# A change to a kernel

A Trainium2 kernel in raw Bass. Each change is traced through the code before it is run; then its result is given, and at the end why.

## The inputs

The reference program's inputs, by name, type and shape:

~~~text
x: float32 [6250, 256]
src: int32 [106250]
dst: int32 [106250]
L0_gnn_W_gcn: float32 [256, 64]
L0_gnn_b_gcn: float32 [64]
L0_gnn_W_out: float32 [64, 256]
L0_gnn_b_out: float32 [256]
L0_mix_w_qkv: float32 [256, 768]
L0_mix_b_qkv: float32 [768]
L0_mix_kln_g: float32 [32]
L0_mix_kln_b: float32 [32]
L0_mix_vln_g: float32 [32]
L0_mix_vln_b: float32 [32]
L0_mix_w1: float32 [256, 256]
L0_mix_b1: float32 [256]
L0_mix_w2: float32 [256, 256]
L0_mix_b2: float32 [256]
L0_ffn_Wr: float32 [256, 8]
L0_ffn_br: float32 [8]
L0_ffn_W1: float32 [8, 256, 256]
L0_ffn_b1: float32 [8, 256]
L0_ffn_g1: float32 [8, 256]
L0_ffn_be1: float32 [8, 256]
L0_ffn_m1: float32 [8, 256]
L0_ffn_v1: float32 [8, 256]
L0_ffn_W2: float32 [8, 256, 256]
L0_ffn_b2: float32 [8, 256]
L0_ffn_g2: float32 [8, 256]
L0_ffn_be2: float32 [8, 256]
L0_ffn_m2: float32 [8, 256]
L0_ffn_v2: float32 [8, 256]
L0_ffn_Wo: float32 [8, 256, 256]
L0_ffn_bo: float32 [8, 256]
L1_gnn_W: float32 [256, 256]
L1_gnn_att_src: float32 [8, 32]
L1_gnn_att_dst: float32 [8, 32]
L1_gnn_bias: float32 [256]
L1_mix_w_qkv: float32 [256, 1536]
L1_mix_w_out: float32 [512, 256]
L1_mix_b_out: float32 [256]
L1_ffn_W_gat: float32 [256, 16]
L1_ffn_att_src: float32 [4, 4]
L1_ffn_att_dst: float32 [4, 4]
L1_ffn_b_gat: float32 [16]
L1_ffn_ln_gamma: float32 [16]
L1_ffn_ln_beta: float32 [16]
L1_ffn_W1: float32 [4, 256, 512]
L1_ffn_b1: float32 [4, 512]
L1_ffn_W2: float32 [4, 512, 256]
L1_ffn_b2: float32 [4, 256]
L1_ffn_edge_index: int32 [2, 131072]
~~~

## The kernel

This version passes the check below. Parts that the changes do not touch are left out, as marked.

~~~python
import math
from contextlib import ExitStack
import concourse.bass as bass
from concourse import mybir
F32 = mybir.dt.float32
BF16 = mybir.dt.bfloat16
I32 = mybir.dt.int32
U32 = mybir.dt.uint32
ALU = mybir.AluOpType
ACT = mybir.ActivationFunctionType
AXX = mybir.AxisListType.X
ENG = mybir.EngineType
# ... lines 13 to 18 left out
TPI = 7
ITER = W // TPI
# ... lines 21 to 104 left out
class Norm:
# ... lines 106 to 120 left out
    def statistics(self, v, i):
        for j in range(TPI):
            self.tile_statistics(v, i, j)
        self.aggregate(v, i)
    def tile_statistics(self, v, i, j):
        v.bn_stats(self.stats[:, j], xtile(self.R, TPI * i + j)).then_inc(self.s_stat, 1)
    def aggregate(self, v, i):
        v.wait_ge(self.s_stat, TPI * i + TPI)
        v.sem_inc(self.s_seen, 1)
        for j in range(TPI):
            v.bn_aggr(self.mv[:, j], self.stats[:, j]).then_inc(self.s_mv, 1)
        v.wait_ge(self.s_mv, TPI * i + TPI)
        v.tensor_scalar(self.var[:, :], self.mv[:, :, 1], LN_EPS, None, ALU.add).then_inc(self.s_var, 1)
    def normalise(self, v, i):
        R = self.R
        v.wait_ge(self.s_std, i + 1)
        v.reciprocal(self.rstd[:, :], self.std[:, :]).then_inc(self.s_rstd, 1)
        v.wait_ge(self.s_rstd, i + 1)
        v.wait_ge(self.s_tp, TPI * i)
        for j in range(TPI):
            v.tensor_scalar(self.xn[:, j], xtile(R, TPI * i + j), self.mv[:, j, 0:1], self.rstd[:, j:j + 1],
                            ALU.subtract, ALU.mult).then_inc(self.s_xn, 1)
# ... lines 143 to 193 left out
class Prelude:
# ... lines 195 to 207 left out
    def store(cls, R, lo, n):
        return R.XT[:, :, :].rearrange("p c n -> p (c n)")[:, lo:lo + n]
    @classmethod
    def weights(cls, R):
        return cls.store(R, 0, C * cls.KV).rearrange("p (c n) -> p c n", c=C)
# ... lines 213 to 216 left out
        at = C * self.KV
# ... lines 218 to 277 left out
    def sync(self, s):
# ... lines 279 to 284 left out
        for n in range(W):
# ... lines 286 to 296 left out
            elif 0 <= k - len(loads) < TPI:
# ... lines 298 to 313 left out
    def tensor(self, t):
        R = self.R
        def edges(q):
            b = q % self.ROWS
            t.wait_ge(self.s_hot, q + 1)
            t.wait_ge(self.s_rows[b], 16 * GROUP * (q // self.ROWS + 1))
            if q >= 2:
                t.wait_ge(self.s_acc, GROUP * (q - 1))
            for u in range(GROUP):
                for k in range(PARTS):
                    mm = t.matmul(self.pe[:, q % 2, u * GCOL:(u + 1) * GCOL], self.hot[:, q % self.HOTS, :, u],
                                  self.rows[:, b, u, k * GCOL:(k + 1) * GCOL], start=(k == 0), stop=(k == PARTS - 1))
            mm.then_inc(self.s_sum, 1)
# ... lines 327 to 344 left out
        for n in range(W + self.LAG):
# ... lines 346 to 349 left out
            for q in self.share(n) if n < W else ():
                edges(q)
        for q in self.late(0):
            edges(q)
# ... lines 354 to 358 left out
        for q in self.late(1):
            edges(q)
# ... lines 361 to 370 left out
        for q in self.late(2):
            edges(q)
# ... lines 373 to 382 left out
        for q in self.late(3):
            edges(q)
    def scalar(self, a):
# ... lines 386 to 407 left out
        for n in range(W + 1):
# ... lines 409 to 412 left out
            if n < W:
                a.activation(R.X[:, n, :], R.X[:, n, :], ACT.Identity, bias=R.less[:, n:n + 1],
                             scale=R.more[:, n:n + 1]).then_inc(self.s_node, 1)
    def vector(self, v):
# ... lines 417 to 427 left out
        def add_edges(q):
            aws = placed(v, columns_of(acc, self.windows(ENG.DVE, q)))
            one_hot(q + self.HOTS - 1)
            v.wait_ge(self.s_sum, q + 1)
            for u, aw in enumerate(aws):
                if GROUP * q + u:
                    v.wait_ge(self.s_acc, GROUP * q + u)
                v.tensor_tensor(aw, aw, self.pe[:, q % 2, u * GCOL:(u + 1) * GCOL], ALU.add).then_inc(self.s_acc, 1)
# ... lines 436 to 478 left out
        for n in range(W + 1):
# ... lines 480 to 483 left out
            for q in self.share(n) if n < W else ():
                add_edges(q)
# ... lines 486 to 492 left out
        for q in self.late(0):
            add_edges(q)
# ... lines 495 to 509 left out
        for q in self.late(1):
            add_edges(q)
# ... lines 512 to 517 left out
        for q in self.late(2):
            add_edges(q)
# ... lines 520 to 523 left out
        for q in self.late(3):
            add_edges(q)
class Front:
# ... lines 527 to 545 left out
        at = C * Prelude.KV
# ... lines 547 to 726 left out
    def scalar(self, a):
# ... lines 728 to 745 left out
        def normalise(i, j):
            if i >= ITER:
                return
            n = TPI * i + j
            a.wait_ge(nm.s_rstd, i + 1)
            if i:
                a.wait_ge(nm.s_tp, n - TPI + 1)
            a.activation(nm.xn[:, j], R.X[:, n, :], ACT.Identity, bias=R.less[:, n:n + 1],
                         scale=nm.rstd[:, j:j + 1]).then_inc(nm.s_xn, 1)
# ... lines 755 to 777 left out
        for j in range(TPI):
            normalise(0, j)
        for n in range(W):
# ... lines 781 to 790 left out
            if j >= 2:
                normalise(i + 1, j - 2)
            if j == TPI - 1:
                normalise(i + 1, j - 1)
                normalise(i + 1, j)
# ... lines 796 to 802 left out
    def vector(self, v):
# ... lines 804 to 820 left out
        def rates(i):
# ... lines 822 to 824 left out
            st.then(v.tensor_scalar(R.more[:, TPI * i:TPI * (i + 1)], nm.rstd[:, :], 1.0, None, ALU.add))
# ... lines 826 to 1005 left out
class RouterSort:
# ... lines 1007 to 1027 left out
    def span(cls, u):
        if u < cls.UNIT1:
            lo = cls.PIECE * (u - 1)
            return max(lo, 0), max(min(lo + cls.PIECE, cls.FIRST), 0)
        k, part = divmod(u - cls.UNIT1, 3)
        lo = cls.FIRST + sum(cls.FREE + n for n in range(1, k + 1))
        if part == 0:
            return lo, lo + k + 1
        lo += k + 1 + (part - 1) * (cls.FREE // 2)
        return lo, lo + cls.FREE // 2
    @classmethod
    def turns(cls, u):
        return u is not None and cls.UNIT1 <= u < cls.COUNT0 and (u - cls.UNIT1) % 3 < 2
    @classmethod
    def rounds(cls, u):
        return sum(cls.turns(k) for k in range(u))
    @classmethod
    def where(cls, s, u):
        return (s + cls.rounds(u + 1)) % 2
# ... lines 1047 to 1060 left out
        for b in range(4):
            k = 4 * half + b
            mm = t.transpose(bank[:, b * P:(b + 1) * P], src[:, k * P:(k + 1) * P], self.R.ident[:, :])
        return mm
    def tensor_total(self, t, bank):
        t.wait_ge(self.s_cnt, W)
        return t.matmul(bank[:, 0:W], self.R.ones[:, :], self.cnt[:, :], start=True, stop=True)
    def turned(self, u, half):
        return self.key[self.where(self.span(u)[0], u)][:, half * FB // 2:(half + 1) * FB // 2]
    def compare(self, v, st, s, u):
        k, b = self.SUB[s]
        d = 1 << (b if b < self.FREE else b - self.FREE)
        src = self.key[self.where(s, u)][:, :].rearrange("p (n two d) -> p n two d", two=2, d=d)
        dst = self.key[self.where(s + 1, u)][:, :].rearrange("p (n two d) -> p n two d", two=2, d=d)
        v.tensor_tensor(dst[:, :, 0, :], src[:, :, 0, :], src[:, :, 1, :], ALU.min).then_inc(self.s_step, 1)
        st.n += 1
        st.then(v.tensor_tensor(dst[:, :, 1, :], src[:, :, 0, :], src[:, :, 1, :], ALU.max))
    def flip(self, v, st, k, tile):
        if k < self.FREE - 1:
            x = tile[:, :].rearrange("p (n q d) -> p n (q d)", q=4, d=1 << k)[:, :, 1 << k:3 << k]
            st.then(v.tensor_scalar(x, x, -1.0, None, ALU.mult))
        elif k == self.FREE - 1:
            for half in range(2):
                x = tile[:, half * FB // 2:(half + 1) * FB // 2]
                c = 8 if half else 0
                st.then(v.tensor_scalar(x, x, self.sign[:, c:c + 1], None, ALU.mult))
        else:
            c = k - self.FREE + 1
            st.then(v.tensor_scalar(tile[:, :], tile[:, :], self.sign[:, c:c + 1], None, ALU.mult))
    def build(self, v, st):
        v.wait_ge(self.s_part, 1)
        st.then(v.tensor_scalar(self.gray[:, 0:1], self.part[:, :], 1, None, ALU.arith_shift_right))
        st.then(v.tensor_tensor(self.gray[:, 1:2], self.gray[:, 0:1], self.part[:, :], ALU.bitwise_xor))
        st.then(v.tensor_scalar(self.bits[:, 0:1], self.part[:, :], 1, None, ALU.bitwise_and))
        for c in range(1, 8):
            st.then(v.tensor_scalar(self.bits[:, c:c + 1], self.gray[:, 1:2], c - 1, 1, ALU.arith_shift_right,
                                    ALU.bitwise_and))
        st.then(v.tensor_scalar(self.sign[:, 0:8], self.bits[:, :], -2.0, 1.0, ALU.mult, ALU.add))
        st.then(v.tensor_scalar(self.sign[:, 8:9], self.sign[:, 0:1], -1.0, None, ALU.mult))
        v.wait_ge(self.s_rec, 32)
        key = self.key[0][:, :].bitcast(I32)
        high = self.key[1][:, :].bitcast(I32)
        st.then(v.tensor_scalar(high, high, SPAN - 1, KEY0 >> SBITS, ALU.min, ALU.add))
        st.then(v.tensor_scalar(high, high, SBITS, None, ALU.logical_shift_left))
        st.then(v.tensor_scalar(key, key, SPAN - 1, None, ALU.min))
        st.then(v.tensor_tensor(key, key, high, ALU.bitwise_or))
        x = self.key[0][:, :].rearrange("p (n two d) -> p n two d", two=2, d=2)[:, :, 1, :]
        st.then(v.tensor_scalar(x, x, -1.0, None, ALU.mult))
    def quarter(self, u, part, lo, hi):
        at, of = (max(part - 2, 0), 2) if self.turns(u) else (part, 4)
        if self.turns(u) and part < 2:
            return range(0)
        return range(lo + (hi - lo) * at // of, lo + (hi - lo) * (at + 1) // of)
    def vector(self, v, st, u, part):
        if u == 0 and part == 2:
            self.build(v, st)
        elif 0 < u < self.COUNT0:
            if self.turns(u) and part == 2:
                v.wait_ge(self.s_back, 2 * self.rounds(u + 1))
            for s in self.quarter(u, part, *self.span(u)):
                self.compare(v, st, s, u)
                k, b = self.SUB[s]
                if b == 0 and k < self.LOG:
                    self.flip(v, st, k, self.key[self.where(s + 1, u)])
        elif self.COUNT0 <= u < self.TOTAL:
            lo = 1 + self.COUNTS * (u - self.COUNT0)
            for w in self.quarter(u, part, lo, lo + self.COUNTS):
                last = self.key[self.where(len(self.SUB), u)]
                v.wait_ge(self.s_cnt, w - 1)
                v.tensor_scalar(self.key[self.where(len(self.SUB) + 1, u)][:, :], last[:, :], self.bound(w), None,
                                ALU.is_lt, ALU.add, accum_out=self.cnt[:, w:w + 1]).then_inc(self.s_cnt, 1)
        elif u == self.TOTAL and part == 2:
            v.memset(self.cnt[:, 0:1], 0.0).then_inc(self.s_cnt, 1)
        if u < self.COUNT0 and part == 3:
            v.sem_inc(self.s_piece, 1)
    @staticmethod
    def bound(w):
        return math.ldexp(1.0 + (w * P << SBITS) / (1 << 23) % 1.0, (KEY0 >> 23) + (w * P << SBITS >> 23) - 127)
class Stage1:
    ROWS = 5
# ... lines 1141 to 1146 stand in the diff
        return GSLOTS // GROUP if k == W else -(-(-(-k * (GB + W - 2) // (W - 1))) // GROUP)
    @classmethod
    def first(cls):
        return cls.total(0)
    @classmethod
    def need(cls, n):
# ... lines 1153 to 1159 stand in the diff
                lo = mark + (cls.need(n) - mark) * (u - at) // (end - at)
                return lo, mark + (cls.need(n) - mark) * (u + 1 - at) // (end - at)
            mark, at = cls.need(n), end
        return mark, mark
    @classmethod
    def share(cls, u, k):
        lo, hi = cls.groups(u)
        return range(lo + (hi - lo) * k // 4, lo + (hi - lo) * (k + 1) // 4)
    @staticmethod
    def sorting(c, e):
        if c == ITER - 1:
            return 5 * (ITER - 1) + e
        return 5 * c + e - 1 if 1 <= e <= 5 else None
    def uses(self):
        def coming(n, what, count):
            return [(what, n, k) for k in range(count)]
        PAIRS = self.PAIRS
        out = coming(0, "mix", 4) + coming(0, "ht", 2) + coming(0, "y", PAIRS) + coming(0, "xt", PAIRS)
        out += coming(0, "lg", 1)
        for c in range(ITER):
            more = c + 1 < ITER
            for e in range(E0):
                su = self.sorting(c, e)
                turn = RouterSort.turns(su)
                out += [("sort", su, 0)] * turn
                if e == 7 and more:
                    out += coming(c + 1, "y", PAIRS)
                out += [("sort", su, 1)] * turn
                out += [("gt", c, 0), ("gt", c, 1)] * (e == 0)
                out += [("mix", c + 1, e)] * (e < 4 and more)
                if e == 6 and more:
                    out += coming(c + 1, "ht", 2)
                out += [("bo", c, e - 1)] * (1 <= e <= PAIRS)
                out += [("sum", 0, 0)] * (su == RouterSort.TOTAL + 1)
                if e == 7 and more:
                    out += coming(c + 1, "xt", PAIRS) + coming(c + 1, "lg", 1)
        return out
    def __init__(self, f, nc, R, A):
        self.nc, self.R, self.A = nc, R, A
        self.GROUPS = self.need(ITER - 1)
        self.acc = R.gacc
        PAIRS = self.PAIRS
        store = R.XT[:, :, :].rearrange("p c n -> p (c n)")
        size = E0 * C * D
        def weights(k):
            return store[:, k * size:(k + 1) * size].rearrange("p (e c d) -> p e c d", e=E0, c=C)
        self.w1, self.w2, self.wo = (weights(k) for k in range(3))
        self.wa = store[:, 3 * size:3 * size + GH * GC]
        self.s_att, self.s_att_used = f.sem("att"), f.sem("attused")
        self.mw2 = R.ahead.mw2
        self.wout = R.ahead.wout
        self.b2 = R.ahead.b2
        self.bg = R.ahead.bg
        self.wr = R.ahead.wr
        self.br = R.ahead.br
        self.bo, self.bop = R.ahead.bo, R.ahead.bop
        self.gs = f.sb("gs", [P, TPI, PARTS * 32])
        self.gb = f.sb("gb", [P, TPI, E0], BF16)
        self.bn = R.ahead.bn
        self.scale = f.sb("scale", [P, 2, E0 * C])
        self.shift = f.sb("shift", [P, 2, E0 * C])
        self.rows = f.sb("rows", [P, self.ROWS, GROUP, GPAD], BF16)
        self.hot = f.sb("hot", [P, self.HOTS, P, GROUP], BF16)
        self.count = f.sb("count", [P, P, GROUP], BF16)
        self.xm = R.ahead.xm
        self.hid = f.sb("hid", [P, C, TOK])
        self.hf = f.sb("hf", [P, TPI, GCOL])
        self.nd = f.sb("nd", [P, TPI])
        self.ht = f.sb("ht", [GCOL, TPI, P])
        self.stats = f.sb("stats", [P, TPI, 6])
        self.mv = f.sb("mv", [P, TPI, 2])
        self.var = f.sb("var", [P, TPI])
        self.std = f.sb("std", [P, TPI])
        self.rstd = f.sb("rstd", [P, TPI])
        self.xn = f.sb("xn", [P, TPI, D])
        self.xt = f.sb("xt", [P, C, TOK])
        self.lg = f.sb("lg", [P, TPI, E0])
        self.mx = f.sb("mx", [P, TPI])
        self.gate = f.sb("gate", [P, 2, TPI, E0])
        self.gt = f.sb("gt", [PARTS * 32, TPI, P], BF16)
# ... lines 1240 to 1261 left out
        self.at = {u: k for k, u in enumerate(self.uses())}
        self.free, acts = [], 0
        for what, n, k in self.uses():
            if what == "y":
                self.free.append((self.s_x, 2 * TPI * n + min(2 * k + 2, TPI)))
            elif what == "bo":
                self.free.append((self.s_x, 2 * TPI * n + TPI + min(2 * k + 2, TPI)))
            elif what == "lg":
                self.free.append((self.s_lr, n + 1))
            elif what == "sum":
# ... lines 1272 to 1333 left out
    def tensor(self, t):
# ... lines 1335 to 1344 left out
        def edges(q):
            b = q % self.ROWS
            t.wait_ge(self.s_hot, q + 1)
            t.wait_ge(self.s_rows[b], 16 * GROUP * (q // self.ROWS + 1))
            if q >= 2:
                t.wait_ge(self.s_acc, GROUP * (q - 1))
            for u in range(GROUP):
                for k in range(PARTS):
                    mm = t.matmul(self.pe[:, q % 2, u * GCOL:(u + 1) * GCOL], self.hot[:, q % self.HOTS, :, u],
                                  self.rows[:, b, u, k * GCOL:(k + 1) * GCOL], start=(k == 0), stop=(k == PARTS - 1))
            mm.then_inc(self.s_sum, 1)
# ... lines 1356 to 1371 left out
                mm = t.transpose(self.bank("ht", n, k)[0:GCOL, (j - 4 * k) * P:(j - 4 * k + 1) * P], self.hf[:, j, :],
                                 R.ident[:, :])
            mm.then_inc(self.s_side, 1)
        def rest(n, k):
            take("y", n, k)
            if k == 0:
                t.wait_ge(self.s_sa, self.free[self.at["ht", n, 1]][1])
            for j in self.pair(k):
                o = self.bank("y", n, k)[:, (j - 2 * k) * D:(j - 2 * k + 1) * D]
                for c in range(C):
                    t.matmul(o, self.hid[:, c, j * P:(j + 1) * P], self.mw2[:, c, :], start=(c == 0), stop=False)
                mm = t.matmul(o, self.ht[:, j, :], self.wout[:, :], start=False, stop=True)
            mm.then_inc(self.s_side, 1)
        def turn_rows(n, k):
            take("xt", n, k)
            t.wait_ge(self.s_xn, TPI * n + self.pair(k)[-1] + 1)
            for j in self.pair(k):
                for c in range(C):
                    o = (2 * (j - 2 * k) + c) * P
                    mm = t.transpose(self.bank("xt", n, k)[:, o:o + P], self.xn[:, j, c * P:(c + 1) * P], R.ident[:, :])
            mm.then_inc(self.s_side, 1)
        def logits(n):
            take("lg", n, 0)
            t.wait_ge(self.s_sa, self.free[self.at["xt", n, self.PAIRS - 1]][1])
            for j in range(TPI):
                for c in range(C):
                    mm = t.matmul(self.side[:, j * E0:(j + 1) * E0], self.xt[:, c, j * P:(j + 1) * P], self.wr[:, c, :],
                                  start=(c == 0), stop=(c == C - 1))
            mm.then_inc(self.s_side, 1)
        def turn_gates(n, k):
            take("gt", n, k)
            t.wait_ge(self.s_gate, n + 1)
            for j in range(4 * k, min(4 * k + 4, TPI)):
                mm = t.transpose(self.side[0:PARTS * 32, (j - 4 * k) * P:(j - 4 * k + 1) * P], self.gs[:, j, :],
                                 R.ident[:, :])
            mm.then_inc(self.s_side, 1)
        def gated_bias(n, k):
            take("bo", n, k)
            if k == 0:
                t.wait_ge(self.s_sa, self.free[self.at["gt", n, 1]][1])
            for j in self.pair(k):
                mm = t.matmul(self.side[:, (j - 2 * k) * D:(j - 2 * k + 1) * D], self.gt[:, j, :], self.bop[:, :],
                              start=True, stop=True)
            mm.then_inc(self.s_side, 1)
        def sorting(u, half):
            take("sort", u, half)
            self.sort.tensor_turn(t, u, half, self.side).then_inc(self.s_side, 1)
        def layer(c, e, l, k):
            h, fb = divmod(k, 2)
            unit = E0 * c + e
            m = 4 * (2 * unit + l) + k
            if c == 0 and l == 0 and k == 0:
                t.wait_ge(self.s_w[e], 48)
            if m >= 3:
                t.wait_ge(self.s_g, m - 2)
            if l and fb == 0:
                t.wait_ge(self.s_g, 8 * unit + 2 * h + 2)
            if e == 0 and l == 0 and fb == 0:
                t.wait_ge(self.s_sa, self.free[self.at["xt", c, (1, self.PAIRS - 1)[h]]][1])
            src = self.h1 if l else self.xt
            for i in range(C):
                mm = t.matmul(self.ph[:, m % 3, 0:HALF], (self.w1, self.w2)[l][:, e, i, fb * P:(fb + 1) * P],
                              src[:, i, h * HALF:(h + 1) * HALF], start=(i == 0), stop=(i == C - 1))
            mm.then_inc(self.s_h, 1)
        def last(c, e, k):
            unit = E0 * c + e
            q = self.PAIRS * unit + k
            if k < 2:
                t.wait_ge(self.s_g, 8 * unit + 6 + 2 * k)
            if q >= 2:
                t.wait_ge(self.s_a, TPI * ((q - 1) // self.PAIRS) + 2 * ((q - 1) % self.PAIRS))
            for j in self.pair(k):
                for i in range(C):
                    mm = t.matmul(self.po[:, q % 2, j - 2 * k, :], self.h2[:, i, j * P:(j + 1) * P],
                                  self.wo[:, e, i, :], start=(i == 0), stop=(i == C - 1))
            mm.then_inc(self.s_o, 1)
        t.wait_ge(self.s_made, 1)
        for q in range(4):
            mix(0, q)
        for k in range(2):
# ... lines 1452 to 1462 stand in the diff
                unit = E0 * c + e
                su = self.sorting(c, e)
                for q in self.share(unit, 0):
                    edges(q)
                for k in range(4):
                    if e == 7 and more:
                        rest(c + 1, k)
                    layer(c, e, 1, k)
                    if k == 2 and self.sort.turns(su):
                        sorting(su, 0)
                for q in self.share(unit, 1):
                    edges(q)
                if self.sort.turns(su):
                    sorting(su, 1)
                if e == 0:
                    turn_gates(c, 0)
                if e + 1 < E0:
                    for k in range(4):
                        layer(c, e + 1, 0, k)
                for q in self.share(unit, 2):
                    edges(q)
                if e == 0:
                    turn_gates(c, 1)
                for k in range(self.PAIRS):
                    if k == 2:
                        for q in self.share(unit, 3):
                            edges(q)
                        if 1 <= e <= self.PAIRS:
                            gated_bias(c, e - 1)
                        if su == self.sort.TOTAL + 1:
                            take("sum", 0, 0)
                            self.sort.tensor_total(t, self.side).then_inc(self.s_side, 1)
                    last(c, e, k)
                    if k == 0 and e < 4 and more:
                        mix(c + 1, e)
                    if k < 2 and e == 6 and more:
                        turn_sums(c + 1, k)
                    if k and e == 7 and more:
                        turn_rows(c + 1, k - 1)
                if e == 7 and more:
                    layer(c + 1, 0, 0, 0)
                    turn_rows(c + 1, self.PAIRS - 1)
                    layer(c + 1, 0, 0, 1)
                    logits(c + 1)
                    layer(c + 1, 0, 0, 2)
                    layer(c + 1, 0, 0, 3)
    def scalar(self, a):
        def arrived(what, n, k):
            a.wait_ge(self.s_side, self.at[what, n, k] + 1)
        def mixed(n, q):
            arrived("mix", n, q)
            fb, h = divmod(q, 2)
            a.activation(self.hid[:, fb, h * HALF:(h + 1) * HALF], self.bank("mix", n, q)[:, 0:HALF], ACT.Gelu,
                         bias=self.R.beff[:, fb:fb + 1]).then_inc(self.s_sa, 1)
        def degree_root(n):
            a.wait_ge(self.s_nd, n + 1)
            a.activation(self.nd[:, :], self.nd[:, :], ACT.Sqrt).then_inc(self.s_ndr, 1)
        def sums_turned(n, k):
            arrived("ht", n, k)
            m = min(4, TPI - 4 * k)
            a.activation(self.ht[:, 4 * k:4 * k + m, :],
                         self.bank("ht", n, k)[0:GCOL, 0:m * P].rearrange("p (j t) -> p j t", j=m), ACT.Copy)\
                .then_inc(self.s_sa, 1)
        def spread_root(n):
            a.wait_ge(self.s_var, n + 1)
            a.activation(self.std[:, :], self.var[:, :], ACT.Sqrt).then_inc(self.s_std, 1)
        def rows_turned(n, k):
            arrived("xt", n, k)
            m = len(self.pair(k))
            a.activation(self.xt[:, :, 2 * k * P:(2 * k + m) * P].rearrange("p c (j t) -> p j c t", j=m),
                         self.bank("xt", n, k)[:, 0:m * C * P].rearrange("p (j c t) -> p j c t", j=m, c=C), ACT.Copy)\
                .then_inc(self.s_sa, 1)
        def gates_exp(n):
            a.wait_ge(self.s_lg, n + 1)
            a.activation(self.lg[:, :, :], self.lg[:, :, :], ACT.Exp).then_inc(self.s_ex, 1)
        def gates_turned(n, k):
            arrived("gt", n, k)
            m = min(4, TPI - 4 * k)
            a.activation(self.gt[:, 4 * k:4 * k + m, :],
                         self.side[0:PARTS * 32, 0:m * P].rearrange("p (j t) -> p j t", j=m), ACT.Copy).then_inc(self.s_sa, 1)
# ... lines 1543 to 1571 left out
        for c in range(ITER):
            more = c + 1 < ITER
            for e in range(E0):
# ... lines 1575 to 1585 left out
                if e == 6 and more:
# ... lines 1587 to 1592 left out
                if e < 4 and more:
                    mixed(c + 1, e)
                if e == 6 and more:
                    for k in range(2):
                        sums_turned(c + 1, k)
                if e == 7 and more:
# ... lines 1599 to 1603 left out
    def vector(self, v):
# ... lines 1605 to 1621 left out
        def add_edges(qs):
            for q in qs:
                t = GROUP * (self.first() + q)
                _, ws = self.nc.values_load_multi_w_load_instructions(
                    R.gwin[0:1, t:t + GROUP], engines=(ENG.DVE,), min_val=0, max_val=W - 1,
                    skip_runtime_bounds_check_because="a count of at most W - 1 windows")
                aws = placed(v, columns_of(self.acc, ws))
                one_hot(q + self.HOTS - 1)
                v.wait_ge(self.s_sum, q + 1)
                for u, aw in enumerate(aws):
                    if GROUP * q + u:
                        v.wait_ge(self.s_acc, GROUP * q + u)
                    v.tensor_tensor(aw, aw, self.pe[:, q % 2, u * GCOL:(u + 1) * GCOL], ALU.add).then_inc(self.s_acc, 1)
# ... lines 1635 to 1664 left out
        def aggregate(n):
            v.wait_ge(self.s_bs, TPI * (n + 1))
            for j in range(TPI):
                v.bn_aggr(self.mv[:, j], self.stats[:, j]).then_inc(self.s_mv, 1)
            v.wait_ge(self.s_mv, TPI * (n + 1))
            v.tensor_scalar(self.var[:, :], self.mv[:, :, 1], LN_EPS, None, ALU.add).then_inc(self.s_var, 1)
        def deviation(n):
            v.wait_ge(self.s_std, n + 1)
            st.then(v.reciprocal(self.rstd[:, :], self.std[:, :]))
            if n:
                v.wait_ge(self.s_side, self.at["xt", n - 1, self.PAIRS - 1] + 1)
        def normalise(n, k):
            for j in self.pair(k):
                v.tensor_scalar(self.xn[:, j], x(n, j), self.mv[:, j, 0:1], self.rstd[:, j:j + 1], ALU.subtract,
                                ALU.mult).then_inc(self.s_xn, 1)
# ... lines 1680 to 1690 left out
            st.then(v.tensor_reduce(self.mx[:, :], self.lg[:, :, :], AXX, ALU.add))
            st.then(v.reciprocal(self.mx[:, :], self.mx[:, :]))
            st.then(v.tensor_tensor(self.gate[:, n % 2], self.lg[:, :, :], wide, ALU.mult))
            if n:
                v.wait_ge(self.s_side, self.at["gt", n - 1, 1] + 1)
            g4 = self.gs[:, :, :].rearrange("p j (k e) -> p j k e", e=32)
            def every(x):
                return x.unsqueeze(2).to_broadcast([P, TPI, PARTS, E0])
            st.then(v.tensor_copy(self.gb[:, :, :], self.gate[:, n % 2]))
            st.then(v.tensor_copy(g4[:, :, :, 0:E0], every(self.gb[:, :, :])))
            st.then(v.tensor_tensor(self.lg[:, :, :], self.gate[:, n % 2], self.gb[:, :, :], ALU.subtract))
            st.then(v.tensor_copy(self.gb[:, :, :], self.lg[:, :, :]))
            st.then(v.tensor_copy(g4[:, :, :, E0:2 * E0], every(self.gb[:, :, :])))
            st.then(v.tensor_tensor(self.lg[:, :, :], self.lg[:, :, :], self.gb[:, :, :], ALU.subtract))
            st.then(v.tensor_copy(g4[:, :, :, 2 * E0:3 * E0], every(self.lg[:, :, :])))
            v.sem_inc(self.s_gate, 1)
        def add_bias(n, k):
            arrived("bo", n, k)
            before = E0 * n + k + (k < 2)
            for j in self.pair(k):
                v.wait_ge(self.s_a, TPI * before + j + 1)
                v.tensor_tensor(x(n, j), x(n, j), self.side[:, (j - 2 * k) * D:(j - 2 * k + 1) * D], ALU.add)\
                    .then_inc(self.s_x, 1)
        def weighted(c, e, k):
            unit = E0 * c + e
            q = self.PAIRS * unit + k
            v.wait_ge(self.s_o, q + 1)
            if e == 0 and k == 0:
                v.wait_ge(self.s_x, 2 * TPI * c + TPI)
            if e == k + 1 + (k < 2):
                v.wait_ge(self.s_x, 2 * TPI * c + TPI + self.pair(k)[-1] + 1)
            for j in self.pair(k):
                if e >= 1:
                    v.wait_ge(self.s_a, TPI * (unit - 1) + j + 1)
                v.scalar_tensor_tensor(x(c, j), self.po[:, q % 2, j - 2 * k, :], self.gate[:, c % 2, j, e:e + 1], x(c, j),
                                       ALU.mult, ALU.add).then_inc(self.s_a, 1)
        def extra_columns(k, c):
            v.wait_ge(self.s_att, 16 * (k + 2))
            st.then(v.tensor_tensor(self.wa, R.wext[:, c, 0:GH * GC], R.att[:, :], ALU.mult))
            v.sem_inc(self.s_att_used, 1)
            o = GH * GC + k * GH
            st.then(v.tensor_reduce(R.wext[:, c, o:o + GH], self.wa.rearrange("p (h c) -> p h c", h=GH), AXX, ALU.add))
        def final_statistics(n, js):
            for j in js:
                v.wait_ge(self.s_a, TPI * E0 * n + TPI * (E0 - 1) + j + 1)
                v.bn_stats(self.last_stats[:, j], x(n, j)).then_inc(self.s_ls, 1)
        def kept_statistics(n, js):
            v.wait_ge(self.s_ls, TPI * n + js[-1] + 1)
            for j in js:
                v.bn_aggr(self.last_mv[:, j], self.last_stats[:, j]).then_inc(self.s_lm, 1)
            for j in js:
                v.wait_ge(self.s_lm, TPI * n + j + 1)
                v.tensor_copy(R.spread[:, bass.ds(win[n][j], 1), :].rearrange("p a d -> p (a d)"), self.last_mv[:, j])\
                    .then_inc(self.s_lk, 1)
        st.then(v.tensor_tensor(self.wout[GCN:GCOL, :], self.wout[GCN:GCOL, :], self.b2[GCN:GCOL, :], ALU.add))
        v.sem_inc(self.s_made, 1)
        scale, shift, bn = self.scale, self.shift, self.bn
        st.then(v.tensor_scalar(scale[:, :, :], bn[:, :, 4, :], BN_EPS, None, ALU.add))
        v.sem_inc(self.s_bn, 1)
        gather_sums(0, 0)
        v.wait_ge(self.s_bnr, 1)
        st.then(v.reciprocal(scale[:, :, :], scale[:, :, :]))
        st.then(v.tensor_tensor(scale[:, :, :], scale[:, :, :], bn[:, :, 1, :], ALU.mult))
        st.then(v.tensor_tensor(shift[:, :, :], bn[:, :, 0, :], bn[:, :, 3, :], ALU.subtract))
        st.then(v.tensor_tensor(shift[:, :, :], shift[:, :, :], scale[:, :, :], ALU.mult))
        st.then(v.tensor_tensor(shift[:, :, :], shift[:, :, :], bn[:, :, 2, :], ALU.add))
        v.sem_inc(self.s_scaled, 1)
        finish_sums(0)
        st.then(v.memset(self.gs[:, :, :], 0.0))
        st.then(v.tensor_copy(self.bop[:, :], self.bo[:, :]))
        for k in range(1, PARTS):
            st.then(v.tensor_tensor(self.bo[:, :], self.bo[:, :], self.bop[:, :], ALU.subtract))
            for b in range(k, PARTS):
                st.then(v.tensor_copy(self.bop[32 * b:32 * (b + 1), :], self.bo[32 * b:32 * (b + 1), :]))
        v.tensor_copy(self.count[:, :, :], R.iota[:, :].unsqueeze(2).to_broadcast([P, P, GROUP])).then_inc(self.s_cnt, 1)
        v.wait_ge(self.s_cnt, 1)
        for q in range(self.HOTS - 1):
            one_hot(q)
        take_rest(0)
        aggregate(0)
# ... lines 1771 to 1777 stand in the diff
                unit = E0 * c + e
                su = self.sorting(c, e)
                add_edges(self.share(unit, 0))
                if e == 0:
                    weigh_gates(c)
                if e == 6 and more:
                    gather_sums(c + 1, self.share(unit, 0).stop)
                if e == 7 and more:
                    take_rest(c + 1)
                if su is not None:
                    self.sort.vector(v, sst, su, 0)
                if e == 3 and 2 <= c < 4:
                    extra_columns(0, c - 2)
                if e in (3, 5) and c == 5:
# ... lines 1792 to 1817 stand in the diff
                        v.wait_ge(self.s_side, self.at["sum", 0, 0] + 1)
                        v.tensor_copy(R.fstart[:, :], self.side[:, 0:W]).then_inc(self.s_total, 1)
                    if e == E0 - 1 and not more:
                        if k:
                            kept_statistics(c, self.pair(k - 1))
# ... lines 1823 to 1828 stand in the diff
class RouterTables:
    J = -(-(-(-(FSLOTS + TURN) // P) * P) // P)
    def __init__(self, f, nc, R):
        self.nc, self.R = nc, R
        J = self.J
        self.si = f.sb("qsi", [P, W], I32)
        self.bi = f.sb("qbi", [P, W], I32)
        self.row = f.sb("qrow", [P, 3, W])
        self.key = f.sb("qkey", [P, W])
        self.col = f.sb("qcol", [P, 4, P])
        self.rank = f.sb("qrank", [P, 1])
        self.less = f.sb("qless", [P, W])
        self.move = f.sb("qmove", [P, W])
        self.order = f.sb("qorder", [P, 3, W])
        self.named = f.sb("qnamed", [1, 2, W], I32)
        self.one = f.sb("qone", [P, W])
        self.ends = f.sb("qends", [P, W])
        self.gaps = f.sb("qgaps", [P, 2, W])
        self.slot_i = f.sb("qslot_i", [P, J], I32)
        self.slot = f.sb("qslot", [P, J])
        at = C * Stage2.KV + 2 * J * P
        self.cmp, self.mul = (Stage2.store(R, at + k * J * (W - 1), J * (W - 1)).rearrange("p (j w) -> p j w", j=J)
                              for k in range(2))
        self.win = f.sb("qwin", [P, J])
        self.blk = f.sb("qblk", [P, J])
        self.off = f.sb("qoff", [P, J])
        self.blk_i = f.sb("qblk_i", [P, J], U32)
        self.win_i = f.sb("qwin_i", [J, P], I32)
        self.s_wins, self.s_wint, self.s_wini = (f.sem(n) for n in ("qwins", "qwint", "qwini"))
        self.edge = f.sb("qedge", [P, J, P], I32)
        self.srci = f.sb("qsrci", [P, 2, P], I32)
        self.dsti = f.sb("qdsti", [P, 2, P], I32)
        at = C * Stage2.KV
        self.srcf, self.dstf = (Stage2.store(R, at + k * J * P, J * P).rearrange("p (j e) -> p j e", e=P) for k in range(2))
        self.dstb = f.sb("qdstb", [P, J, P], BF16)
        self.src_ix = f.sb("qsrc_ix", [P, J * P], U32)
        self.dst_rel = f.sb("qdst_rel", [P, J * P], BF16)
        self.pt = f.ps("qpt", [P, 2, 512])
        self.pc = f.ps("qpc", [P, 512])
        self.po = f.ps("qpo", [P, 512])
        (self.s_made, self.s_step, self.s_keyed, self.s_columns, self.s_moved, self.s_ordered, self.s_tabbed, self.s_cut,
         self.s_split, self.s_turned, self.s_put, self.s_out, self.s_short) = (f.sem(n) for n in (
            "qmade", "qstep", "qkeyed", "qcolumns", "qmoved", "qordered", "qtabbed", "qcut", "qsplit", "qturned", "qput",
            "qout", "qshort"))
        self.s_gath = [f.sem(f"qgath{j}") for j in range(J)]
    def pool(self, g):
        g.iota(self.slot_i[:, :], pattern=[[P, self.J]], base=0, channel_multiplier=1).then_inc(self.s_made, 1)
        g.memset(self.one[:, :], 1.0).then_inc(self.s_made, 1)
        g.wait_ge(self.s_tabbed, 1)
        for j in range(self.J):
            g.indirect_dma_start(self.edge[:, j], None, self.R.fkeys,
                                 bass.IndirectOffsetOnAxis(self.blk_i[:, j:j + 1], 0)).then_inc(self.s_gath[j], 16)
    def keys(self, v, st):
        R, row, last = self.R, self.row, W - 1
        v.wait_ge(self.s_made, 2)
        st.then(v.tensor_copy(self.slot[:, :], self.slot_i[:, :]))
        st.then(v.tensor_copy(self.si[:, :], R.fstart[:, :]))
        st.then(v.tensor_scalar(self.bi[:, :], self.si[:, :], 7, None, ALU.arith_shift_right))
        st.then(v.tensor_copy(row[:, 0, :], self.bi[:, :]))
        st.then(v.tensor_tensor(row[:, 1, 0:last], row[:, 0, 1:W], row[:, 0, 0:last], ALU.subtract))
        st.then(v.tensor_scalar(row[:, 1, last:W], row[:, 0, last:W], -1.0, float(FB - 1), ALU.mult, ALU.add))
        st.then(v.tensor_scalar(row[:, 1, :], row[:, 1, :], 1.0, None, ALU.add))
        st.then(v.tensor_copy(row[:, 2, :], R.iota[:, 0:W]))
        st.then(v.scalar_tensor_tensor(self.key[:, :], row[:, 1, :], 64.0, row[:, 2, :], ALU.mult, ALU.add))
        st.then(v.memset(self.key[:, last:W], float(1 << 20)))
        v.sem_inc(self.s_keyed, 1)
    def ranks(self, v, st):
        v.wait_ge(self.s_columns, 1)
        st.then(v.tensor_copy(self.col[0:W, :, :], self.pc[0:W, 0:4 * P].rearrange("p (k e) -> p k e", k=4)))
        st.then(v.tensor_scalar(self.less[0:W, :], self.key[0:W, :], self.col[0:W, 3, 0:1], None, ALU.is_lt, ALU.add,
                                accum_out=self.rank[0:W, 0:1]))
        st.then(v.tensor_scalar(self.move[0:W, :], self.R.iota[0:W, 0:W], self.rank[0:W, 0:1], None, ALU.is_equal))
        v.sem_inc(self.s_moved, 1)
    def places(self, v, st):
        order, last, J = self.order, W - 1, self.J
        v.wait_ge(self.s_ordered, 1)
        st.then(v.tensor_copy(order[:, :, :], self.po[:, 0:3 * W].rearrange("p (k w) -> p k w", k=3)))
        st.then(v.tensor_copy(self.named[0:1, 0, :], order[0:1, 2, :]))
        st.then(v.tensor_copy(self.named[0:1, 1, :], self.po[0:1, 3 * W:4 * W]))
        st.then(v.tensor_tensor_scan(self.ends[:, :], self.one[:, :], order[:, 1, :], 0.0, ALU.mult, ALU.add))
# ... lines 1909 to 1985 left out
def table1(nc, R, A):
    EXT = GROW + GH
    KV = 2 * HEADS * HC1
    with Phase(nc, "tab1") as f:
# ... lines 1990 to 2001 left out
        with nc.Block() as block:
# ... lines 2003 to 2032 left out
            def _(v):
                st = Steps(v, s_st)
                def normalise(i):
                    for j in range(TPI):
                        n = TPI * i + j
                        if i:
                            v.wait_ge(nm.s_tp, n - TPI + 1)
                        v.tensor_scalar(nm.xn[:, j], xtile(R, n), R.spread[:, n, 0:1], rstd[:, n:n + 1], ALU.subtract,
                                        ALU.mult).then_inc(nm.s_xn, 1)
                        if i == ITER - 1 and j:
                            rt.put(v, range(j - 1, j))
# ... lines 2044 to 2046 left out
                normalise(0)
                qst = Steps(v, rt.s_step)
                rt.keys(v, qst)
                for i in range(ITER):
                    if i + 1 < ITER:
                        normalise(i + 1)
# ... lines 2053 to 2119 left out
class Stage2:
# ... lines 2121 to 2136 left out
    def store(cls, R, lo, n):
        return R.XT[:, :, :].rearrange("p c n -> p (c n)")[:, lo:lo + n]
    @classmethod
    def weights(cls, R):
        return cls.store(R, 0, C * cls.KV).rearrange("p (c n) -> p c n", c=C)
# ... lines 2142 to 2144 left out
        at = C * self.KV
# ... lines 2146 to 2213 left out
    def sync(self, s):
# ... lines 2215 to 2219 left out
        def features(n):
            if n - self.XTB >= W:
                s.wait_ge(self.s_mix, n - self.XTB - W + 1)
            elif n >= self.XTB:
# ... lines 2224 to 2542 left out
def router_table(nc, R, A):
    FX = FH * FC
    EXT = FX + 2 * FH
    with Phase(nc, "rtab") as f:
# ... lines 2547 to 2562 left out
        with nc.Block() as block:
# ... lines 2564 to 2659 left out
            def _(a):
                def normalise(i, j):
                    if i >= ITER:
                        return
                    n = TPI * i + j
                    a.wait_ge(nm.s_rstd, i + 1)
                    if i:
                        a.wait_ge(nm.s_tp, n - TPI + 1)
                    a.activation(nm.xn[:, j], R.X[:, n, :], ACT.Identity, bias=less[:, j:j + 1],
                                 scale=nm.rstd[:, j:j + 1]).then_inc(nm.s_xn, 1)
                nm.scalar_root(a, 0)
                for j in range(TPI):
                    normalise(0, j)
                nm.scalar_root(a, 1)
                for i in range(ITER):
                    for j in range(TPI):
                        nm.scalar_copy(a, i, j)
                        if j >= 2:
                            normalise(i + 1, j - 2)
                    for j in range(TPI - 2, TPI):
                        normalise(i + 1, j)
# ... lines 2681 to 2699 left out
class Stage3:
# ... lines 2701 to 2717 left out
    def total(cls, k):
        return cls.GROUPS if k == W else -(-(-(-k * (FB + W - 2) // (W - 1))) // GROUP)
# ... lines 2720 to 2755 left out
        self.py = f.ps("py", [P, 2, 512])
# ... lines 2757 to 2917 left out
    def scalar(self, a):
# ... lines 2919 to 2975 left out
        for u in range(len(self.judged)):
# ... lines 2977 to 2979 left out
            elif self.ready[u] + 1 >= self.GROUPS:
# ... lines 2981 to 3219 left out
def build(nc, A, out):
# ... lines 3221 to 3233 left out
    with Phase(nc, "all") as f, ExitStack() as late:
# ... lines 3235 to 3246 left out
        with Phase(nc, "graph") as g:
# ... lines 3248 to 3258 left out
            with Phase(nc, "gcn") as h, ExitStack() as ahead:
                R.gacc = h.sb("acc", [P, W, GCOL])
                with Phase(nc, "kv") as kv:
                    R.kvsum = kv.sb("sum", [P, 512])
                    R.less = kv.sb("less", [P, W])
                    R.more = kv.sb("more", [P, W])
# ... lines 3265 to 3343 left out
~~~

## The check

Each version is built for the chip and then run in the instruction-level simulator with its race detector on. The run must end, and the outputs must be finite and agree with the reference within bounds. A version can fail by a data race, a semaphore race, a deadlock, NaN or inf, wrong values, a read of memory that it has not written, or a refusal by the build. The simulator fills memory that was never written with NaN and refuses most reads of bytes that still belong to an earlier tile.

## Change 1, to the kernel above

~~~diff
--- before.py
+++ after.py
@@ -1141,6 +1141,7 @@
     HOTS = 3
     PAIRS = -(-TPI // 2)
     UNITS = ITER * E0
+    HEAD = 4
     @classmethod
     def total(cls, n):
         k = TPI * (n + 1)
@@ -1153,7 +1154,7 @@
         return cls.total(n) - cls.first()
     @classmethod
     def groups(cls, u):
-        mark, at = cls.need(0), 0
+        mark, at = cls.HEAD, 0
         for n in range(1, ITER):
             end = E0 * (n - 1) + 6
             if u < end:
@@ -1452,11 +1453,15 @@
             turn_sums(0, k)
         for k in range(self.PAIRS):
             rest(0, k)
+        for q in range(self.HEAD // 2):
+            edges(q)
         for k in range(self.PAIRS):
             turn_rows(0, k)
         logits(0)
         for k in range(4):
             layer(0, 0, 0, k)
+        for q in range(self.HEAD // 2, self.HEAD):
+            edges(q)
         for c in range(ITER):
             more = c + 1 < ITER
             for e in range(E0):
@@ -1771,7 +1776,9 @@
         deviation(0)
         for k in range(self.PAIRS):
             normalise(0, k)
+        add_edges(range(self.HEAD // 2))
         take_logits(0)
+        add_edges(range(self.HEAD // 2, self.HEAD))
         for c in range(ITER):
             more = c + 1 < ITER
             for e in range(E0):
@@ -1792,26 +1799,25 @@
                     extra_columns(1, e // 2 - 1)
                 if e < TPI and c:
                     final_statistics(c - 1, (e,))
-                elif c:
-                    kept_statistics(c - 1, range(TPI))
+                if e == 7 and more:
+                    aggregate(c + 1)
                 add_edges(self.share(unit, 1))
                 if e == 6 and more:
                     finish_sums(c + 1)
-                if e == 7 and more:
-                    aggregate(c + 1)
                 if su is not None:
                     self.sort.vector(v, sst, su, 1)
+                if e == 7 and more:
+                    deviation(c + 1)
+                    normalise(c + 1, 0)
                 add_edges(self.share(unit, 2))
                 if su is not None:
                     self.sort.vector(v, sst, su, 2)
-                if e == 7 and more:
-                    deviation(c + 1)
                 for k in range(self.PAIRS):
                     if k == 2:
                         add_edges(self.share(unit, 3))
                         if 1 <= e <= self.PAIRS:
                             add_bias(c, e - 1)
-                    if e == 7 and more:
+                    if k and e == 7 and more:
                         normalise(c + 1, k)
                     weighted(c, e, k)
                     if k == 1 and su == self.sort.KEEP:
@@ -1823,6 +1829,8 @@
                         final_statistics(c, self.pair(k))
                     if k == 1 and su is not None:
                         self.sort.vector(v, sst, su, 3)
+                if e == 7 and c:
+                    kept_statistics(c - 1, range(TPI))
                 if e == 7 and more:
                     take_logits(c + 1)
         kept_statistics(ITER - 1, self.pair(self.PAIRS - 1))
~~~

### Trace

**Step 1. The hunks in order.**
- H1: a class constant `HEAD = 4`.
- H2: `groups` starts from `mark = HEAD` instead of `need(0)`. It feeds `share`, and so the `q` indices of `edges` and `add_edges`.
- H3: tensor runs `edges(0..1)` after `rest(0, k)` and `edges(2..3)` after `layer(0, 0, 0, k)`. This touches `pe[:, q % 2]`, `hot`, `rows`, `s_hot`, `s_rows`, `s_acc` and `s_sum`.
- H4: vector runs `add_edges(0..1)` before `take_logits(0)` and `add_edges(2..3)` after it.
- H5: in unit `e == 7`, `aggregate(c + 1)` moves ahead of share 1, `deviation` and `normalise(c + 1, 0)` move ahead of share 2, and `kept_statistics(c - 1, ...)` leaves its place before share 1.
- H6: `kept_statistics(c - 1, range(TPI))` now stands after the `for k in range(self.PAIRS)` loop. It touches `last_stats`, `last_mv`, `R.spread`, `s_ls`, `s_lm` and `s_lk`.

**Step 2. Does every group run once on both engines (H1, H2)?**
`need(0) = total(0) - first() = 0`, so the old start was 0. The new start is 4, with groups 0 to 3 issued by hand. For u = 0, lo = 4 + (need(1) - 4)·0//6 = 4. For u = 5, hi = need(1). Later intervals are unchanged. Tensor and vector share the same `share`, so the sequences agree if `need(1)` is at least 4. GSLOTS and GB are not printed, so that size is not formed here.

**Step 3. Can the head block (H3, H4)?**
Vector issues one-hots 0 and 1 through `for q in range(self.HOTS - 1): one_hot(q)` before the head. `edges(0)` waits `s_hot` 1 and `edges(1)` waits 2, so both are covered. Neither waits on `s_acc`.

`add_edges(0)` makes `one_hot(2)`, waits `s_sum` 1, and raises `s_acc` to GROUP. `add_edges(1)` makes `one_hot(3)`. `edges(2)` then waits `s_hot` 3 and `s_acc` GROUP·1, both supplied before `take_logits(0)`. `edges(3)` waits `s_hot` 4 and `s_acc` 2·GROUP, supplied likewise.

Tensor issues `edges(0)` and `edges(1)` ahead of `turn_rows(0, k)` and `logits(0)`, while vector has already issued all of `normalise(0, k)`, so there is no cycle there. `edges(2)` follows `layer(0, 0, 0, 3)`, whose `s_g` waits are met by scalar lines left out. Vector reaches `add_edges(2)` only after logits, which tensor issues earlier. Slot 0 of `pe` is rewritten at q = 2 only after its adds completed through `s_acc`. The loader for `rows` is left out. Its per-buffer counts are first use for q = 0 to 3, since ROWS is 5.

**Step 4. Does the head disturb the sums of iteration 0?**
`gather_sums(0, 0)` and `finish_sums(0)` both stand before the head on vector, and nothing printed reads `acc` for iteration 0 after them.

**Step 5. The moved `aggregate`, `deviation` and `normalise` (H5).**
In unit e = 7 `take_rest(c + 1)` precedes `aggregate`, and `v.wait_ge(self.s_bs, TPI * (n + 1))` still covers the stats. `aggregate` waits its own `s_mv` before the `var` write.

`deviation` waits `s_std` n + 1, from `spread_root`, whose call site is left out. Up to that point tensor has issued all of layer(c, 7, 1, k) before share 1, so scalar is not visibly held by anything vector does after share 2.

`deviation` also ends with the wait for the last "xt" transposes of n - 1, which still precedes `normalise(c + 1, 0)`, the writer of `xn`. `rstd` comes through `st.then`. In the loop `if k and e == 7 and more` drops only k = 0, so each pair is written once and `s_xn` keeps its order. The reorder holds on the printed lines.

**Step 6. Where does the moved `kept_statistics` stand for a middle c?**
Take c = 2, e = 7. `final_statistics(1, (e,))` for e = 0..6 filled `last_stats`, so `s_ls` = 14. The k loop has no final statistics, because `not more` is false. After it, `kept_statistics(1, 0..6)` waits `s_ls` 7·1 + 7 = 14, raises `s_lm` from 7 to 14, and waits 8 to 14. The next overwrite of `last_stats` is at c = 3, e = 0, after those waits. This trip is sound.

**Step 7. What of the last c?**
Let c = L = ITER - 1, e = 7, so `more` is false. Before the change, the branch `elif c:` ran `kept_statistics(L - 1, range(TPI))` ahead of share 1, raising `s_lm` to 7L before the k loop.

After the change the k loop comes first, and it contains:
`if e == E0 - 1 and not more:` / `if k:` / `kept_statistics(c, self.pair(k - 1))`, with `final_statistics(c, self.pair(k))` beside it.

Semaphore values on entry: `s_ls` = 7L, from e = 0..6. `s_lm` = 7(L - 1), since the last kept call was for L - 2, at the end of c = L - 1.
- k = 0: `final_statistics(L, {0, 1})` overwrites `last_stats[:, 0]` and `[:, 1]`, which still hold the uncollected values of iteration L - 1. `s_ls` becomes 7L + 2.
- k = 1: `kept_statistics(L, {0, 1})` waits `s_ls` ≥ 7L + 2, which is met. Two `bn_aggr` raise `s_lm` to 7(L - 1) + 2 = 7L - 5. Then `v.wait_ge(self.s_lm, TPI * n + j + 1)` with n = L, j = 0 asks for 7L + 1.

**Step 8. Can anything else raise `s_lm`?**
The printed increments are only the `bn_aggr` lines in `kept_statistics`, all on vector. The seven increments of the L - 1 call now sit after the k loop on the same queue, behind the wait. A queue cannot pass its own wait, and the count stays six short. In numbers, for ITER = 7 (illustrative; ITER exceeds 5 because of `c == 5`): `s_lm` is 37 and the wait is for 43.

No schedule avoids this. Tensor then stalls too, as `last` needs `s_a` from `weighted`.

**Step 9. Weighing.**
Had the wait not blocked, the lost statistics of iteration L - 1 for j = 0, 1 would be wrong values. The hang precedes the late read, so it is met first. The head and the earlier normalisation close on the printed lines, save for the size of `need(1)` and the unseen loader. The forecast is a vector queue stuck at k = 1 of the last unit, on `s_lm`.

Verdict before the run: it deadlocks (chance of passing: 3 in 100).

### Result

The version deadlocked.

~~~text
DeadlockException: Deadlock detected!
simulate(): machine quiescent with 5 timeline(s) still parked — deadlock:
  Core 0: DVE waits for an instruction of its own.
  Core 0: DVE is stuck at I-109702 (FusedRegOps, just before kernel.py:1748): st1_lm (Sem148) is 37 and must be >= 43. DVE I-21842 (BNStatsAggregate, kernel.py:1745) would add 1, but comes 9 instructions after this wait, on the same engine; 11 more instructions would add to it.
  Core 0: PL is stuck at I-29634 (EventSemaphore, just before kernel.py:60): barrier_Pool_Activation_PE_DVE_SP_gather (Sem96) is 3 and must be >= 4. DVE I-29629 (Drain, just after kernel.py:1748) would add 1, but comes 51 instructions after I-109702, where DVE is stuck; 36 more instructions would add to it.
  Core 0: SP is stuck at I-29632 (EventSemaphore, just after kernel.py:1053): barrier_Pool_Activation_PE_DVE_SP_release (Sem97) is 0 and must be >= 1. PL I-29635 (EventSemaphore, just before kernel.py:60) would add 4, but comes 1 instruction after I-29634, where PL is stuck; 9 more instructions would add to it.
  Core 0: ACT is stuck at I-29626 (EventSemaphore, just after kernel.py:1562): barrier_Pool_Activation_PE_DVE_SP_release (Sem97) is 0 and must be >= 1. PL I-29635 (EventSemaphore, just before kernel.py:60) would add 4, but comes 1 instruction after I-29634, where PL is stuck; 9 more instructions would add to it.
  ... the rest is left out
~~~

## Trying a fix

Step 7 found this fault: the DVE line's `st1_lm` at 37, needing 43, is its 7L - 5 against 7L + 1 for L = 6. The repair can collect iteration L - 1 before the last unit's pair loop; the old place serves, for the last iteration only.

~~~diff
--- before.py
+++ after.py
@@ -1800,4 +1800,6 @@
                 if e < TPI and c:
                     final_statistics(c - 1, (e,))
+                elif c and not more:
+                    kept_statistics(c - 1, range(TPI))
                 if e == 7 and more:
                     aggregate(c + 1)
@@ -1830,5 +1832,5 @@
                     if k == 1 and su is not None:
                         self.sort.vector(v, sst, su, 3)
-                if e == 7 and c:
+                if e == 7 and c and more:
                     kept_statistics(c - 1, range(TPI))
                 if e == 7 and more:
~~~

In the last unit `s_lm` reaches 42 and `last_stats` is read before the pair loop refills it, so the first pair's wait for 43 is met by its own `bn_aggr`. Earlier iterations keep the later place, and each collection still runs once. No tile or semaphore is added. What remains is a value fault from the head or the early normalisation that the deadlock hid; the printed waits speak against one. Chance of passing: 88 in 100.

The patched version passed the check.

The run confirms the order and the counts in the simulator; the patched version was not run on a chip. The patch cures the fault: the counts that the first pair's wait needs now come before it, and nothing is waived. It gives up the later place of `kept_statistics` for the last iteration alone. The head and the early normalisation passed along with it, but no run tested either alone.

## Why change 1 failed

The rule comes from the code and the message: an engine cannot pass its own wait, so the counts for that wait which only the same engine raises must precede it on that queue. Before the change, `elif c:` made the call ahead of the pair loop, which protected the last iteration.

A chip would likely hang too (not run): the code cannot satisfy the wait, a cause of hangs that the Trainium skill lists under "Debugging Trainium Hangs".

The trace in hindsight. The forecast was right, by the real cause. Step 7 decided it, and Step 8's values are the message's.

One statement is false and one is too narrow. Step 8, "Tensor then stalls too, as `last` needs `s_a` from `weighted`": with `E0` = 8, the final `last` waits for 7·55 + 4 = 389, which `weighted` at k = 1 reaches before the stuck call. The gather barrier at 3 of 4 lacks only DVE. Step 9, "the lost statistics of iteration L - 1 for j = 0, 1": with no block, the loop would overwrite all seven slots before the late call.

Step 2's size of `need(1)`, Step 3's unseen loader and Step 5's unseen `spread_root` site rested on left-out lines. The patched version keeps those changes and passes, which settles them for the simulator.

To carry over. When a call that raises a cumulative semaphore is moved across a loop, run the last trip by hand. A branch for the final iteration may issue the next call of the same helper inside that loop, whose absolute wait counts need the earlier increments.
